# A change to a kernel

A Trainium2 kernel in raw Bass. Each change is traced through the code before it is run; then its result is given, and at the end why.

## The inputs

From the reference program:

~~~python
kernel_name = 'mk_seq_preln_d1_jaxref_r4_a006e2'
~~~

The reference program's inputs, by name, type and shape:

~~~text
L0_attn_x: float32 [2, 2048, 256]
L0_attn_wq: float32 [256, 256]
L0_attn_bq: float32 [256]
L0_attn_wk: float32 [256, 256]
L0_attn_bk: float32 [256]
L0_attn_wv: float32 [256, 256]
L0_attn_bv: float32 [256]
L0_attn_wo: float32 [256, 256]
L0_attn_bo: float32 [256]
L0_attn_w3d: float32 [3, 256]
L0_attn_b3d: float32 [3]
L0_ffn_gate_w: float32 [8, 256]
L0_ffn_gate_bias: float32 [8]
L0_ffn_w1: float32 [8, 256, 256]
L0_ffn_w3: float32 [8, 256, 256]
L0_ffn_w2: float32 [8, 256, 256]
L0_ffn_sw1: float32 [512, 256]
L0_ffn_sw3: float32 [512, 256]
L0_ffn_sw2: float32 [256, 512]
~~~

## The kernel

This version passes the check below. Parts that the changes do not touch are left out, as marked.

~~~python
import concourse.bass as bass
from concourse import mybir
from contextlib import ExitStack
P = 128
NB, S, D = 2, 2048, 256
NT = NB * S // P
TB = S // P
GT = 4
GB = TB // GT
KC = D // P
NX, TOPK = 8, 2
XW = D + NX
# ... lines 13 to 24 left out
NE = 8
# ... lines 26 to 52 left out
def attention_and_experts(nc, x, wv, bv, woT, bo, w3dT, b3d, gateT, gate_bias, wT, sw13T, sw2T, out):
# ... lines 54 to 59 left out
    outer = ExitStack()
    X = outer.enter_context(nc.sbuf_tensor("X", [P, NT, XW], f32))
    st1 = outer.enter_context(nc.sbuf_tensor("st1", [P, NT, 6], f32))
    mv1 = outer.enter_context(nc.sbuf_tensor("mv1", [P, NT, 2], f32))
    ident = outer.enter_context(nc.sbuf_tensor("ident", [P, P], f32))
    eps_col = outer.enter_context(nc.sbuf_tensor("eps_col", [P, 1], f32))
    std1 = outer.enter_context(nc.sbuf_tensor("std1", [P, NT], f32))
    rstd1 = outer.enter_context(nc.sbuf_tensor("rstd1", [P, NT], f32))
    table = outer.enter_context(nc.sbuf_tensor("table", [P, 1], f32))
    before = outer.enter_context(nc.sbuf_tensor("before", [P, P], bf16))
    ones_b = outer.enter_context(nc.sbuf_tensor("ones_b", [P, P], bf16))
    one8 = outer.enter_context(nc.sbuf_tensor("one8", [P, NX], f32))
    keep = outer.enter_context(nc.sbuf_tensor("keep", [P, NX, NT], f32))
    rank = outer.enter_context(nc.sbuf_tensor("rank", [P, NX], f32))
    tile_id = outer.enter_context(nc.sbuf_tensor("tile_id", [P, NSLOT], f32))
    gbias = outer.enter_context(nc.sbuf_tensor("gbias", [P, NX], f32))
    with ExitStack() as first:
        XT_hi = first.enter_context(nc.sbuf_tensor("XT_hi", [P, 2, KC, GT * P], f32r))
        XT_lo = first.enter_context(nc.sbuf_tensor("XT_lo", [P, 2, KC, GT * P], f32r))
    with ExitStack() as first:
        QT = first.enter_context(nc.sbuf_tensor("QT", [P, S], f32r))
        KTh = first.enter_context(nc.sbuf_tensor("KTh", [P, S], f32r))
        KTl = first.enter_context(nc.sbuf_tensor("KTl", [P, S], f32r))
    def whole_and_low(name, shape):
        with nc.sbuf_tensor(name + "_raw", shape, f32) as raw:
            pass
        return raw, outer.enter_context(nc.sbuf_tensor(name + "_lo", shape, f32r))
    sw13_hi = outer.enter_context(nc.sbuf_tensor("sw13_hi", [P, KC, 2 * NS], f32r))
    sw13_raw, sw13_lo = whole_and_low("sw13", [P, KC, 2 * NS])
    sw2_hi = outer.enter_context(nc.sbuf_tensor("sw2_hi", [P, MC, D], f32r))
    sw2_raw, sw2_lo = whole_and_low("sw2", [P, MC, D])
    with ExitStack() as first:
        XN = first.enter_context(nc.sbuf_tensor("XN2", [P, 2, GT, D], f32))
        XT2_hi = first.enter_context(nc.sbuf_tensor("XT2_hi", [P, 2, KC, GT * P], f32r))
        XT2_lo = first.enter_context(nc.sbuf_tensor("XT2_lo", [P, 2, KC, GT * P], f32r))
    with ExitStack() as first:
        def of_choice(name, shape, dt=f32):
            return first.enter_context(nc.sbuf_tensor(name, shape, dt))
        of_choice("ahead_of_choice", [P, N_AT])
        logit = of_choice("logit", [P, NT, NX])
        score = of_choice("score", [P, NT, NX])
        pick = [of_choice(f"pick{k}", [P, NT, NX]) for k in range(TOPK)]
        tmp = of_choice("tmp", [P, NT, NX])
        biased = of_choice("biased", [P, NT, NX])
# ... lines 104 to 114 stand in the diff
        wst = sb("wst", [P, KC, 6])
        wmv = sb("wmv", [P, KC, 2])
        M_hi = sb("M_hi", [P, KC, MW], f32r)
        M_lo = sb("M_lo", [P, KC, MW], f32r)
        bv_col = sb("bv_col", [P, 2, KC])
        bo_all = sb("bo_all", [P, D])
        b3_all = sb("b3_all", [P, 3])
        shift = sb("shift", [P, XW])
        w3_sq = sb("w3_sq", [P, KC, 3])
        reach = sb("reach", [P, 3])
        most = sb("most", [P, 2])
        part = sb("part", [P, 2])
        blank = sb("blank", [P, RW])
        no_row = sb("no_row", [P, NSLOT])
        one_zero = sb("one_zero", [P, TB, 2])
        st = sb("st", [P, TB, 6])
        mv = sb("mv", [P, TB, 2])
        std = sb("std", [P, TB])
        rstd = sb("rstd", [P, TB])
        VO = sb("VO", [P, TB, VW], f32r)
        pos = sb("pos", [P, TB, 3])
        pmax = sb("pmax", [P, 1])
        pbits = sb("pbits", [P, 1], i32)
        magic = sb("magic", [P, 1])
        hsum = sb("hsum", [P, TB, 3])
        l = sb("l", [P, TB, 3])
        terms = sb("terms", [P, TB, 9])
        t3 = sb("t3", [P, TB, 3])
        t3b = sb("t3b", [P, TB, 3])
        nrm = sb("nrm", [P, TB, 2])
        nrm2 = sb("nrm2", [P, TB, 2, 2])
        rden = sb("rden", [P, GT])
        with ExitStack() as first:
            def early(name, shape):
                return first.enter_context(nc.sbuf_tensor(name, shape, f32))
            wv_raw = early("wv_raw", [P, KC, D])
            woT_raw = early("woT_raw", [P, KC, D])
            FQ = early("FQ", [P, TB, P // KR, KR])
            FK = early("FK", [P, TB, P // KR, KR])
            wo_raw = early("wo_raw", [P, KC, D])
            bv_all = early("bv_all", [P, 2, KC, P])
# ... lines 156 to 162 stand in the diff
        wo_ps, w3_ps, wog_ps = bank[2], bank[3][:, 0:PW], bank[3][:, 16:16 + KC * NX]
        P_ps = bank[4][:, 0:GT * PW].rearrange("p (t c) -> p t c", t=GT)
        F_ps = bank[4:8]
        O_ps = (bank[4:8], bank[0:4])
        Q_ps = bank[0:4]
        N_ps = bank[4:8]
        s_x = [sem(f"s_x_group{g}") for g in range(GB)]
        s_zero = sem("s_zero")
        s_wv = sem("s_wv")
        s_wo = sem("s_wo")
        s_w3 = sem("s_w3")
        s_bcol = sem("s_bcol")
        s_b3 = sem("s_b3")
        s_bo = sem("s_bo")
        s_wst = sem("s_wst")
        s_wmv = sem("s_wmv")
        s_wot = sem("s_wot")
        s_wor = sem("s_wor")
        s_wog = sem("s_wog")
        s_wogr = sem("s_wogr")
        s_xg = sem("s_xg")
        s_st1 = sem("s_st1")
        s_mv1 = sem("s_mv1")
        s_xn0 = sem("s_xn0")
        s_t0 = sem("s_t0")
        s_h0 = sem("s_h0")
# ... lines 189 to 194 stand in the diff
        s_re = sem("s_re")
        s_ex0 = sem("s_ex0")
        s_const2 = sem("s_const2")
        s_wc = sem("s_wc")
        s_w3m = sem("s_w3m")
        s_w3c = sem("s_w3c")
        s_Mps = sem("s_Mps")
        s_const = sem("s_const")
        s_cps = sem("s_cps")
        s_bv = sem("s_bv")
        s_shift = sem("s_shift")
        s_xc = sem("s_xc")
        s_chi = sem("s_chi")
        s_M = sem("s_M")
        s_st = sem("s_st")
        s_mv = sem("s_mv")
        s_std = sem("s_std")
        s_rstd = sem("s_rstd")
        s_T = sem("s_T")
        s_xth = sem("s_xth")
        s_xtl = sem("s_xtl")
        s_vps = [sem(f"s_vps{i}") for i in range(2)]
        s_pps = sem("s_pps")
        s_voh = sem("s_voh")
        s_pos = sem("s_pos")
# ... lines 220 to 223 left out
        s_w3q = sem("s_w3q")
        s_rps = sem("s_rps")
        s_reach = sem("s_reach")
        s_part = sem("s_part")
        s_magic = sem("s_magic")
        s_fka = sem("s_fka")
        s_ft = sem("s_ft")
        s_fr = sem("s_fr")
        s_frd = sem("s_frd")
        s_q = sem("s_q")
        s_e2 = sem("s_e2")
        s_diag = sem("s_diag")
        s_dist = sem("s_dist")
        s_exp = sem("s_exp")
        s_eh = sem("s_eh")
        s_eh_act = sem("s_eh_act")
        s_el = sem("s_el")
        s_eb = sem("s_eb")
        s_acc = sem("s_acc")
        s_rd = sem("s_rd")
        s_x1 = sem("s_x1")
        def shared_piece(w):
            n = 2 * KC
            if w < n:
# ... lines 248 to 254 stand in the diff
            q0 = max(P * kt, GT * P * Q)
            w = GT * P * (Q + 1) - q0
            at = off(kt) + q0 - P * kt
            return E[:, at:at + w], q0, w
        blocks = [(Q, kt) for Q in range(GB) for kt in range(GT * Q + GT)]
        NBLK = len(blocks)
        halves = [range(0, GB // 2), range(GB // 2, GB)]
        sq_blocks = [(Q, kt) for half in halves for kt in range(GT * half[-1] + GT)
                     for Q in range(max(kt // GT, half[0]), half[-1] + 1)]
        N_HI_POOL = blocks.index((halves[1][0], 0))
        AHEAD = 3
        N_STAT = NBLK - 6 - TB
        N_EX0 = 21
        NROW = sum(GT * half[-1] + GT for half in halves)
        TURNS = [("Q", 0), ("K", 0), ("Q", 1), ("K", 1), ("Q", 2), ("Q", 3), ("K", 2), ("K", 3)]
        N_FIRST = 3
        BY_DVE = (0, 2)
        def copied_by_act(n):
            return sum(2 if TURNS[m][0] == "K" else 1 for m in range(n) if m not in BY_DVE)
        def copied_by_dve(n):
            return sum(m in BY_DVE for m in range(n))
        def columns(g):
            return slice(g * GT * P, (g + 1) * GT * P)
        def row_of(half, kt):
            q0, q1 = max(P * kt, GT * P * half[0]), GT * P * (half[-1] + 1)
            return E[:, off(kt) + q0 - P * kt:off(kt) + q1 - P * kt]
        @block.sync
        def _(sp):
            for b in range(NB):
                for g in range(GB):
                    n = b * GB + g
                    if b > 0:
                        sp.wait_ge(s_x[g], 16 * b)
                    sp.dma_start(X[:, n * GT:(n + 1) * GT, 0:D], x_v[:, n * GT:(n + 1) * GT, :]).then_inc(s_x[g], 16)
            sp.dma_start(gbias[:, :], gate_bias.rearrange("(a n) -> a n", a=1).to_broadcast([P, NX]))\
              .then_inc(s_gate, 16)
            sp.wait_ge(s_const, 11)
            for i in range(0, NSLOT, 9):
                w = min(9, NSLOT - i)
                sp.dma_start(xs_p[:, i:i + w, :], blank[:, :].unsqueeze(1).to_broadcast([P, w, RW]))\
                  .then_inc(s_zero, 16)
            sp.wait_ge(s_zero, 128)
            sp.dma_start(xs_p[:, :, HOME:HOME + 1], no_row[:, :].unsqueeze(2), allow_slow_non_contiguous=True)\
              .then_inc(s_zero, 16)
            sp.wait_ge(s_zero, 144)
            sp.wait_ge(s_q, NB * NBLK)
            sp.dma_start(sw13_raw[:, :, :], sw13T.rearrange("(c p) n -> p c n", p=P)).then_inc(s_w[0], 16)
            sp.dma_start(sw2_raw[:, :, :], sw2T.rearrange("(c p) n -> p c n", p=P)).then_inc(s_w[1], 16)
        @block.gpsimd
        def _(pool):
# ... lines 305 to 318 left out
            for b in range(NB):
                if b > 0:
                    pool.wait_ge(s_eb, b * NBLK + NE)
# ... lines 322 to 338 left out
                def diagonal(kt):
                    blk = E[:, off(kt):off(kt) + P]
                    pool.wait_ge(s_e2, b * NBLK + sq_blocks.index((kt // GT, kt)) + 1 + NQ)
# ... lines 342 to 346 left out
                def high_part(n):
                    blk, _, w = block_of(*blocks[n])
                    pool.wait_ge(s_exp, b * NBLK + n + 1)
                    pool.wait_ge(s_eb, b * NBLK + n + 1)
                    pool.tensor_copy(E_hi[:, n % NE, 0:w], blk).then_inc(s_eh, 1)
# ... lines 352 to 377 left out
                for n in range(NE):
# ... lines 379 to 381 left out
                for n in range(NE, N_HI_POOL):
# ... lines 383 to 396 left out
        @block.scalar
        def _(act):
# ... lines 399 to 409 left out
            for b in range(NB):
# ... lines 411 to 414 left out
                def group_hi(g):
                    for c in range(KC):
                        act.wait_ge(s_T, KC * (b * GB + g) + c + 1)
                        act.activation(XT_hi[:, g % 2, c, :], T_ps[g % 2][c][:, :], ACT.Copy).then_inc(s_xth, 1)
# ... lines 419 to 434 left out
                for g in range(GB):
# ... lines 436 to 440 left out
                    if b == 0 and g == 1:
                        act.wait_ge(s_cps, 1)
                        act.wait_ge(s_rps, 1)
                        act.activation(shift[:, :], bank[6][:, 0:XW], ACT.Copy).then_inc(s_c, 1)
# ... lines 445 to 482 left out
                def high_part(n):
                    blk, _, w = block_of(*blocks[n])
                    act.wait_ge(s_exp, b * NBLK + n + 1)
                    act.wait_ge(s_eb, b * NBLK + n + 1)
                    act.activation(E_hi[:, n % NE, 0:w], blk, ACT.Copy).then_inc(s_eh_act, 1)
                def shared_hi(w):
                    raw, hi, _ = shared_piece(w)
                    act.wait_ge(s_w[w // (2 * KC)], 16)
                    act.activation(hi, raw, ACT.Copy).then_inc(s_shi, 1)
                rows = n = 0
                for half in halves:
                    for kt in range(GT * half[-1] + GT):
# ... lines 495 to 497 left out
                        act.wait_ge(s_e2, b * NBLK + sq_blocks.index((half[-1], kt)) + 1 + NQ)
# ... lines 499 to 501 left out
                    if b + 1 == NB and rows == NROW:
                        act.wait_ge(s_mv1, TB)
# ... lines 504 to 506 left out
                    for Q in half:
                        for kt in range(GT * Q + GT):
                            blk = block_of(Q, kt)[0]
                            act.activation(blk, blk, ACT.Exp, scale=-SCALE).then_inc(s_exp, 1)
                            if n - AHEAD >= N_HI_POOL:
                                high_part(n - AHEAD)
                            if b + 1 == NB and n == N_EX0:
                                act.wait_ge(s_re, 3)
                                act.activation(tmp[:, 0:TB, :], logit[:, 0:TB, :], ACT.Exp).then_inc(s_ex0, 1)
                            if b + 1 == NB and n >= NBLK - AHEAD:
                                shared_hi(n - (NBLK - AHEAD))
                            n += 1
                for n in range(NBLK - AHEAD, NBLK):
                    high_part(n)
                    if b + 1 == NB:
                        shared_hi(n - NBLK + 2 * AHEAD)
            act.activation(table[:, :], eps_col[:, :], ACT.Sqrt)
            for G in range(2):
                for c in range(KC):
                    act.wait_ge(s_t0, KC * G + c + 1)
                    act.activation(XT2_hi[:, G, c, :], N_ps[KC * G + c][:, :], ACT.Copy).then_inc(s_h0, 1)
        @block.vector
        def _(dve):
# ... lines 530 to 532 left out
            dve.sem_inc(s_x1, 2 * GT)
# ... lines 534 to 553 left out
            def aggregate(t):
                dve.wait_ge(s_st1, t + 1)
                dve.bn_aggr(mv1[:, t, :], st1[:, t, :]).then_inc(s_mv1, 1)
            def group_lo(b, g):
                for c in range(KC):
                    dve.wait_ge(s_xth, KC * (b * GB + g) + c + 1)
                    dve.tensor_tensor(XT_lo[:, g % 2, c, :], T_ps[g % 2][c][:, :],
                                      XT_hi[:, g % 2, c, :].bitcast(f32), ALU.subtract).then_inc(s_xtl, 1)
# ... lines 562 to 569 left out
            for c in range(KC):
                dve.wait_ge(s_wmv, c + 1)
                dve.tensor_scalar(wv_raw[:, c, :], wv_raw[:, c, :], wmv[:, c, 0:1], None, ALU.subtract)\
# ... lines 573 to 578 left out
            dve.tensor_tensor(w3_raw[:, :, :], w3_raw[:, :, :],
                              w3_ps.unsqueeze(1).to_broadcast([P, KC, PW]), ALU.subtract).then_inc(s_w3c, 1)
# ... lines 581 to 584 left out
            dve.tensor_tensor(M_lo[:, :, XW:MW], w3_raw[:, :, :], M_hi[:, :, XW:MW].bitcast(f32), ALU.subtract)\
# ... lines 586 to 589 left out
            for c in range(KC):
                dve.wait_ge(s_chi, c + 1)
                dve.tensor_tensor(M_lo[:, c, 0:XW], M_ps[c][:, 0:XW], M_hi[:, c, 0:XW].bitcast(f32), ALU.subtract)\
# ... lines 593 to 608 left out
            for b in range(NB):
                def value_lo(g, j):
                    t = g * GT + j
                    dve.wait_ge(s_voh, b * TB + t + 1)
                    dve.scalar_tensor_tensor(out=VO[:, t, XW + 2:VW], in0=V_ps[j][:, 0:XW], scalar=rstd[:, t:t + 1],
                                             in1=VO[:, t, 0:XW].bitcast(f32), op0=ALU.mult,
                                             op1=ALU.subtract).then_inc(s_vol, 1)
# ... lines 616 to 654 left out
                put(dve.tensor_scalar(h, hsum[:, :, :], magic[:, 0:1], None, ALU.subtract))
                assert step[0] == N_H
                after(2)
                put(dve.tensor_tensor(l[:, :, :], pos[:, :, :], h, ALU.subtract))
# ... lines 659 to 665 left out
                put(dve.tensor_tensor(ll, l[:, :, :], lh, ALU.subtract))
# ... lines 667 to 680 left out
                put(dve.tensor_tensor(nrm2[:, :, :, 1], nrm[:, :, :], nrm2[:, :, :, 0], ALU.subtract))
# ... lines 682 to 692 left out
                def split_lo(n):
# ... lines 694 to 696 left out
                    else:
                        dve.wait_ge(s_eh_act, (b + 1) * (NBLK - N_HI_POOL) + n + 1 - NBLK)
                    dve.tensor_tensor(E_lo[:, n % NE, 0:w], blk, E_hi[:, n % NE, 0:w].bitcast(f32),
                                      ALU.subtract).then_inc(s_el, 1)
                if b + 1 == NB:
                    aggregate(TB - 1)
                for n, (Q, kt) in enumerate(sq_blocks):
                    blk, _, w = block_of(Q, kt)
                    if n >= NBLK - N_LO:
                        split_lo(n - (NBLK - N_LO))
                    dve.wait_ge(s_q, b * NBLK + n + 1)
                    dve.tensor_scalar(blk, Q_ps[n % NQ][:, 0:w], 0.0, None, ALU.max).then_inc(s_e2, 1)
                def finish(Q, j):
# ... lines 710 to 713 left out
                    else:
                        dve.wait_ge(s_eb, b * NBLK + blocks.index((Q, GT * Q + j)) + 1 + NE)
# ... lines 716 to 720 left out
                    dve.scalar_tensor_tensor(out=wide_tile(X, t), in0=O_ps[Q % 2][j][:, 0:XW], scalar=rden[:, j:j + 1],
                                             in1=wide_tile(X, t), op0=ALU.mult, op1=ALU.add).then_inc(s_x1, 1)
                    dve.wait_ge(s_x1, t + 1 + 2 * GT)
# ... lines 724 to 741 left out
                def choice_of_batch0(n):
# ... lines 743 to 748 left out
                    if n == 17:
                        done(dve.tensor_reduce(red[:, 0:TB], L, AX.X, ALU.max))
                        done(dve.tensor_tensor(L, L, over_e(red), ALU.subtract))
# ... lines 752 to 759 left out
                        done(dve.tensor_tensor(BI, SC, over_t(gbias), ALU.add))
                    if n == 23:
                        highest(0)
                    if n == 27:
                        first_of(0)
                    if n == 28:
                        done(dve.tensor_tensor(PK[0], over_t(rank), over_e(red2), ALU.is_equal))
                        done(dve.tensor_scalar(X[:, 0:TB, FIRST], red2[:, 0:TB], -1.0, float(NX), ALU.mult, ALU.add))
                        done(dve.scalar_tensor_tensor(out=BI, in0=PK[0], scalar=-3.0e38, in1=BI,
                                                      op0=ALU.mult, op1=ALU.add))
                    if n == 29:
                        highest(1)
                    if n == 30:
                        first_of(1)
                    if n == 31:
                        done(dve.tensor_tensor(PK[1], over_t(rank), over_e(red2), ALU.is_equal))
                        done(dve.tensor_tensor(CH, PK[0], PK[1], ALU.add))
                    if n == 32:
                        done(dve.tensor_tensor(TM, PK[1], SC, ALU.mult))
                        done(dve.tensor_reduce(X[:, 0:TB, W1], TM, AX.X, ALU.add))
                    if n == 33:
                        done(dve.tensor_tensor(TM, PK[0], SC, ALU.mult))
                        done(dve.tensor_reduce(X[:, 0:TB, DW], TM, AX.X, ALU.add))
                    if n == 34:
                        done(dve.tensor_tensor(X[:, 0:TB, DW], X[:, 0:TB, DW], X[:, 0:TB, W1], ALU.subtract))
# ... lines 785 to 791 stand in the diff
                                          ALU.subtract, ALU.mult).then_inc(s_xn0, 1)
                def turned_lo(G):
# ... lines 794 to 800 stand in the diff
                        split_lo(n)
                    if b + 1 == NB:
                        choice_of_batch0(n)
                        if n >= NBLK - AHEAD:
                            shared_lo(n - (NBLK - AHEAD))
                        if n == NBLK - 4:
                            group_xn(0)
                    if b + 1 < NB and 0 <= n - N_STAT <= TB:
                        statistics(b + 1, n - N_STAT)
                    if Q > 0 and kt < GT - 1:
                        finish(Q - 1, kt)
                        if kt == GT - 2:
                            finish(Q - 1, kt + 1)
                if b + 1 == NB:
                    group_xn(1)
                    for w in range(AHEAD, 2 * AHEAD):
                        shared_lo(w)
                    turned_lo(0)
                for j in range(GT):
                    finish(GB - 1, j)
                    if b + 1 < NB and j == 1:
                        group_lo(b + 1, 0)
                    if b + 1 == NB and j == 1:
                        turned_lo(1)
                if b + 1 < NB:
                    over_std(b + 1, 0, GB)
            aggregate(NT - 1)
        @block.tensor
        def _(pe):
            pe.sem_inc(s_eb, NE)
            pe.wait_ge(s_const, 11)
            def group_transpose(b, g):
                G = b * GB + g
                pe.wait_ge(s_x[g], 16 * b + 16)
                for c in range(KC):
                    pe.wait_ge(s_xtl, KC * G + c + 1)
                    for j in range(GT):
                        mm = pe.transpose(T_ps[g % 2][c][:, j * P:(j + 1) * P],
                                          X[:, G * GT + j, c * P:(c + 1) * P], ident[:, :])
                    mm.then_inc(s_T, 1)
            def positions(b):
# ... lines 842 to 844 left out
                for j in range(GT):
                    tok = slice(j * P, (j + 1) * P)
                    for c in range(KC):
                        hi, lo = XT_hi[:, g % 2, c, tok], XT_lo[:, g % 2, c, tok]
                        pe.matmul(P_ps[:, j, :], hi, M_hi[:, c, XW:MW], start=(c == 0), stop=False)
                        pe.matmul(P_ps[:, j, :], hi, M_lo[:, c, XW:MW], start=False, stop=False)
                        mm = pe.matmul(P_ps[:, j, :], lo, M_hi[:, c, XW:MW], start=False, stop=(c == KC - 1))
                mm.then_inc(s_pps, 1)
            def values(b, g, tiles):
                G = b * GB + g
                pe.wait_ge(s_xtl, KC * G + 3 * KC)
                for j in tiles:
# ... lines 857 to 860 left out
                    for c in range(KC):
                        hi, lo = XT_hi[:, g % 2, c, tok], XT_lo[:, g % 2, c, tok]
                        pe.matmul(out, hi, M_hi[:, c, 0:w], start=(c == 0), stop=False)
                        pe.matmul(out, hi, M_lo[:, c, 0:w], start=False, stop=False)
                        mm = pe.matmul(out, lo, M_hi[:, c, 0:w], start=False, stop=(c == KC - 1))
# ... lines 866 to 911 left out
            for b in range(NB):
                for g in range(GB):
# ... lines 914 to 927 left out
                    elif g == 0:
                        group_transpose(b, 1)
                        for j in range(GT):
                            pe.wait_ge(s_x1, b * TB + GT + j + 1)
# ... lines 932 to 956 left out
                for n, (Q, kt) in enumerate(sq_blocks):
# ... lines 958 to 962 left out
                    pe.wait_ge(s_e2, b * NBLK + n + 1)
# ... lines 964 to 969 left out
                for n, (Q, kt) in enumerate(blocks):
                    if b + 1 < NB and n == NBLK - 1:
                        pe.wait_ge(s_x1, b * TB + 2 * GT + GT * (GB - 1))
                        group_transpose(b + 1, 0)
                    if b + 1 == NB and n in (NBLK - 6, NBLK - 3):
                        G = 0 if n == NBLK - 6 else 1
                        pe.wait_ge(s_x1, b * TB + 2 * GT + GT * (GB - 1))
                        pe.wait_ge(s_xn0, GT * G + GT)
                        for c in range(KC):
                            for j in range(GT):
                                mm = pe.transpose(N_ps[KC * G + c][:, j * P:(j + 1) * P],
                                                  XN[:, G, j, c * P:(c + 1) * P], ident[:, :])
                            mm.then_inc(s_t0, 1)
                    pe.wait_ge(s_el, b * NBLK + n + 1)
                    if (Q, kt) == (1, 0):
                        pe.wait_ge(s_e2, (b + 1) * NBLK + NQ)
                    q0 = max(kt, GT * Q)
                    for qt in range(q0, GT * Q + GT):
                        j = qt - GT * Q
                        if kt == 0:
                            pe.wait_ge(s_x1, b * TB + GT * Q + j + 1)
                        cols = slice((qt - q0) * P, (qt - q0 + 1) * P)
                        pe.matmul(O_ps[Q % 2][j][:, 0:XW + 2], E_hi[:, n % NE, cols], VO[:, kt, 0:XW + 2],
                                  start=(kt == 0), stop=False)
                        pe.matmul(O_ps[Q % 2][j][:, 0:XW], E_hi[:, n % NE, cols], VO[:, kt, XW + 2:VW],
                                  start=False, stop=False)
                        mm = pe.matmul(O_ps[Q % 2][j][:, 0:XW + 2], E_lo[:, n % NE, cols], VO[:, kt, 0:XW + 2],
                                       start=False, stop=(kt == qt))
                        if kt == qt and j < GT - 1:
                            mm.then_inc(s_acc, 1)
                    mm.then_inc(s_eb, 1)
    with ExitStack() as ctx:
# ... lines 1002 to 1008 stand in the diff
            first.enter_context(nc.sbuf_tensor("rows_turned", [P, 3, 2 * KC * GT * P], f32))
            sg = first.enter_context(nc.sbuf_tensor("sg", [P, 2, GT * P], f32))
            h_hi = first.enter_context(nc.sbuf_tensor("h_hi", [P, 2, GT * P], f32r))
            with nc.sbuf_tensor("hf", [P, 2, GT * P], f32) as hf:
                pass
            h_lo = first.enter_context(nc.sbuf_tensor("h_lo", [P, 2, GT * P], f32r))
        XS = sb("XS", [P, 4, RW])
        XSN = sb("XSN", [P, 2, D])
        sr = sb("sr", [P, 2, D])
        hr = sb("hr", [P, 2, D])
        is_first = sb("is_first", [P, NSLOT])
        back = sb("back", [P, NSLOT])
        home = sb("home", [P, NSLOT])
        by_weight = sb("by_weight", [P, NSLOT])
        sb("rest", [P, 3272])
        sb("rest1", [P, 2 * GT * P])
        hT_hi = sb("hT_hi", [P, 2, KC, P], f32r)
        hT_lo = sb("hT_lo", [P, 2, KC, P], f32r)
        XST_hi = sb("XST_hi", [P, 2, KC, P], f32r)
        XST_lo = sb("XST_lo", [P, 2, KC, P], f32r)
        with nc.sbuf_tensor("ZT0", [P, GT, D], f32) as ZT0:
            pass
        ZT = [ZT0]
        YS = sb("YS", [P, NYS, D])
        slot_e = sb("slot_e", [P, NT, NX])
        total = sb("total", [P, NX, NT])
        upto = sb("upto", [P, NX, NT])
        passed = sb("passed", [P, NSLOT, NX])
        to_row = sb("to_row", [P, NSLOT], u32)
        slot = [sb(f"slot{k}", [P, NT], u32) for k in range(TOPK)]
        n_i = sb("n_i", [P, NX], i32)
        n_j = sb("n_j", [P, NX], i32)
        n_f = sb("n_f", [P, NX])
        ends = sb("ends", [P, NX])
        base = sb("base", [P, NX])
        which = sb("which", [P, NSLOT])
        expert = sb("expert", [P, NSLOT], i32)
        with nc.sbuf_tensor("W_hi", [P, KC, NX, 3 * D], f32r) as W_hi:
            with nc.sbuf_tensor("W_raw", [P, KC, NX, 3 * D], f32) as W_raw:
                pass
            with nc.sbuf_tensor("W_lo", [P, KC, NX, 3 * D], f32r) as W_lo:
                pass
        YG = sb("YG", [P, NT, TOPK, D])
# ... lines 1052 to 1061 stand in the diff
        s_xn = sem("f_xn")
        s_T = sem("f_T")
        s_xth = sem("f_xth")
        s_xtl = sem("f_xtl")
        s_g = sem("f_g")
        s_u = sem("f_u")
        s_sg = sem("f_sg")
        s_hf = sem("f_hf")
        s_hh = sem("f_hh")
        s_hl = sem("f_hl")
        s_hu = sem("f_hu")
        s_z = sem("f_z")
        s_zf = sem("f_zf")
        s_za = sem("f_za")
        s_r = sem("f_r")
        s_ex = sem("f_ex")
        s_cnt = sem("f_cnt")
        s_slot = sem("f_slot")
        s_sc = [sem(f"f_sc{g}") for g in range(NG)]
        s_cols = sem("f_cols")
        s_sel = sem("f_sel")
        s_sn = sem("f_sn")
        s_wr = sem("f_wr")
        s_wrh = sem("f_wrh")
        s_wrl = sem("f_wrl")
# ... lines 1087 to 1096 left out
        s_s2 = sem("f_s2")
        s_ys = sem("f_ys")
        s_yst = [sem(f"f_yst{i}") for i in range(NYS)]
        s_yg = [sem(f"f_yg{g}") for g in range(NG)]
        s_meta = sem("f_meta")
        s_mt = sem("f_mt")
        s_y = sem("f_y")
        s_yy = sem("f_yy")
        s_out = sem("f_out")
        N_XTL = KC
        LATE = NSLOT - 4
        N_TURNED = 2
        N_EARLY = 4
        HALF = 6
        def place(G):
            return G % 2 if G < HALF else (G - HALF + 1) % 2
        def rows_of(G):
            return XN_next[:, :, :] if G == HALF else XN[:, place(G), :, :]
        def rows_ahead(n):
            return {2: [0], 3: [1]}.get(n - MC * HALF, [])
        def rows_behind(n):
            return {4: [2], 5: [3], 6: [4], 7: [5]}.get(n - MC * HALF, [])
        def pairs_ahead(n):
            return {5: [3], 6: [4], 7: [5]}.get(n - MC * HALF, [])
        def pairs_behind(n):
# ... lines 1122 to 1130 stand in the diff
            sp.wait_ge(s_T, KC * HALF)
            for g in range(NG):
                sp.wait_ge(s_sc[g], 16 * TOPK * GT)
            for k in range(4):
                sp.dma_start(XS[:, k, :], xs_p[:, k, :]).then_inc(s_xs[k], 16)
            for i in range(4, NSLOT):
                sp.wait_ge(s_sn, i - 3)
                sp.wait_ge(s_mt, 2 * (i - 3))
                sp.dma_start(XS[:, i % 4, :], xs_p[:, i, :]).then_inc(s_xs[i % 4], 16)
            for v in range(NYS):
                sp.wait_ge(s_yst[v], rows_back(v))
            for g in range(NG):
                for k in range(TOPK):
                    sp.dma_start(YG[:, g * GT:(g + 1) * GT, k, :],
                                 ys_p[:, k * NT + g * GT:k * NT + (g + 1) * GT, :]).then_inc(s_yg[g], 16)
            for g in range(NG):
                for t in range(g * GT, g * GT + GT):
                    if g < NG - 1:
                        sp.wait_ge(s_y, t + 1)
                    else:
                        sp.wait_ge(s_zf, 2 * g + (t - g * GT) // 2 + 1)
                    sp.dma_start(out_v[:, t, :], X[:, t, 0:D]).then_inc(s_out, 16)
            sp.wait_ge(s_out, 16 * NT)
        @block.gpsimd
        def _(pool):
# ... lines 1156 to 1173 left out
                    pool.wait_ge(s_sc[t // GT - 2], 16 * TOPK * GT)
                for k in range(TOPK):
                    scatter(t, k)
            def meta_of(i):
                row = XS[:, i % 4, :]
                pool.wait_ge(s_xs[i % 4], 16 * (i // 4) + 16)
                pool.wait_ge(s_sel, 2 * i + 2)
                pool.tensor_tensor(home[:, i:i + 1], back[:, i:i + 1], row[:, HOME:HOME + 1], ALU.add).then_inc(s_meta, 1)
                pool.tensor_tensor(by_weight[:, i:i + 1], is_first[:, i:i + 1], row[:, DW:DW + 1], ALU.mult)\
                    .then_inc(s_meta, 1)
                pool.wait_ge(s_meta, 2 * i + 2)
                pool.tensor_copy(to_row[:, i:i + 1], home[:, i:i + 1]).then_inc(s_mt, 1)
                pool.tensor_tensor(by_weight[:, i:i + 1], by_weight[:, i:i + 1], row[:, W1:W1 + 1], ALU.add)\
                    .then_inc(s_mt, 1)
            pool.wait_ge(s_slot, 3)
            for i in range(3):
                meta_of(i)
            for i in range(NSLOT):
                if i + 3 < NSLOT:
                    meta_of(i + 3)
                pool.wait_ge(s_mt, 2 * i + 2)
                pool.wait_ge(s_ys, i + 3)
                pool.indirect_dma_start(out=ys, out_offset=bass.IndirectOffsetOnAxis(ap=to_row[:, i:i + 1], axis=0),
                                        in_=YS[:, i % NYS, :], in_offset=None).then_inc(s_yst[i % NYS], 16)
        @block.scalar
# ... lines 1199 to 1204 stand in the diff
                for c in range(KC):
                    act.wait_ge(s_T, KC * G + c + 1)
                    act.activation(XT_hi[:, place(G), c, :], T_ps[c][:, :], ACT.Copy).then_inc(s_xth, 1)
            def gate_silu(n):
                act.wait_ge(s_g, n + 1)
                if n >= 2:
                    act.wait_ge(s_hf, n - 1)
                act.activation(sg[:, n % 2, :], G_ps[n % 2][:, :], ACT.Silu).then_inc(s_sg, 1)
            def chunk_hi(n):
                act.wait_ge(s_hf, n + 1)
                if n >= 2:
                    act.wait_ge(s_hu, n - 1)
                act.activation(h_hi[:, n % 2, :], hf[:, n % 2, :], ACT.Copy).then_inc(s_hh, 1)
            def shared(groups):
                for G in groups:
                    for n in range(MC * G, MC * G + MC):
                        gate_silu(n)
                        chunk_hi(n)
                        if n % MC == 2 and G + 1 in groups and G + 1 >= N_TURNED:
                            group_hi(G + 1)
                        w = n - MC
                        if w == 0:
                            act.wait_ge(s_wr, 16 * NX)
                        if 0 <= w < KC * NX:
                            act.activation(W_hi[:, w % KC, w // KC, :], W_raw[:, w % KC, w // KC, :],
# ... lines 1230 to 1233 left out
            def hidden_hi(i, v):
                act.wait_ge(s_hT, i + 1)
                act.activation(hT_hi[:, v, :, :], HT_ps[v][:, 0:D].rearrange("p (c n) -> p c n", c=KC), ACT.Copy)\
                   .then_inc(s_hTh, 1)
            def silu(i, v):
                act.wait_ge(s_s1, i + 1)
                act.activation(sr[:, v, :], S_ps[v][:, 0:D], ACT.Silu).then_inc(s_sr, 1)
            def tokens_hi(i, v):
                act.wait_ge(s_xsT, i + 1)
                act.activation(XST_hi[:, v, :, :], XT_ps[v][:, 0:D].rearrange("p (c n) -> p c n", c=KC), ACT.Copy)\
                   .then_inc(s_xsh, 1)
            def output(i, v):
# ... lines 1246 to 1249 left out
                act.activation(YS[:, i % NYS, :], Y_ps[v][:, 0:D], ACT.Copy, scale=by_weight[:, i:i + 1])\
# ... lines 1251 to 1263 left out
        @block.vector
        def _(dve):
# ... lines 1266 to 1270 left out
            def normalised(out, t):
                return dve.tensor_scalar(out, tile_of(X, t), flat(mv[:, bass.ds(t, 1), 0:1]), rstd[:, bass.ds(t, 1)],
                                         ALU.subtract, ALU.mult)
# ... lines 1274 to 1276 left out
            def group_lo(G):
                for c in range(KC):
                    dve.wait_ge(s_xth, KC * G + c + 1)
                    dve.tensor_tensor(XT_lo[:, place(G), c, :], T_ps[c][:, :], XT_hi[:, place(G), c, :].bitcast(f32),
                                      ALU.subtract).then_inc(s_xtl, 1)
            def hidden_whole(n):
# ... lines 1283 to 1286 left out
                dve.tensor_tensor(hf[:, n % 2, :], U_ps[n % 2][:, :], sg[:, n % 2, :], ALU.mult).then_inc(s_hf, 1)
            def hidden_low(n):
                dve.wait_ge(s_hh, n + 1)
                dve.tensor_tensor(h_lo[:, n % 2, :], hf[:, n % 2, :], h_hi[:, n % 2, :].bitcast(f32),
                                  ALU.subtract).then_inc(s_hl, 1)
# ... lines 1292 to 1308 left out
            done(dve.tensor_tensor(L, L, over_e(red), ALU.subtract))
# ... lines 1310 to 1336 left out
            done(dve.tensor_tensor(X[:, TB:NT, DW], X[:, TB:NT, DW], X[:, TB:NT, W1], ALU.subtract))
# ... lines 1338 to 1349 left out
            done(dve.tensor_tensor(base[:, :], ends[:, :], n_f[:, :], ALU.subtract))
# ... lines 1351 to 1382 left out
            def add_shared(G, z):
# ... lines 1384 to 1387 left out
                if G < N_ASIDE:
                    dve.tensor_copy(ZT[G][:, 2 * z:2 * z + 2, :], Z_ps[z][:, :].rearrange("p (t n) -> p t n", t=2))\
# ... lines 1390 to 1393 left out
                dve.tensor_tensor(xz, xz, Z_ps[z][:, :].rearrange("p (t n) -> p t n", t=2), ALU.add).then_inc(s_zf, 1)
# ... lines 1395 to 1400 left out
            def shared(groups):
                for G in groups:
                    for n in range(MC * G, MC * G + MC):
# ... lines 1404 to 1419 left out
                        if 0 <= w < KC * NX:
                            dve.wait_ge(s_wrh, w + 1)
                            dve.tensor_tensor(W_lo[:, w % KC, w // KC, :], W_raw[:, w % KC, w // KC, :],
                                              W_hi[:, w % KC, w // KC, :].bitcast(f32), ALU.subtract)\
# ... lines 1424 to 1441 left out
            def hidden_lo(i, v):
                dve.wait_ge(s_hTh, i + 1)
                dve.tensor_tensor(hT_lo[:, v, :, :], HT_ps[v][:, 0:D].rearrange("p (c n) -> p c n", c=KC),
                                  hT_hi[:, v, :, :].bitcast(f32), ALU.subtract).then_inc(s_hTl, 1)
            def hidden(i, v):
                dve.wait_ge(s_sr, i + 1)
                dve.tensor_tensor(hr[:, v, :], S_ps[v][:, D:2 * D], sr[:, v, :], ALU.mult).then_inc(s_hr, 1)
            def slot_rows(i):
# ... lines 1450 to 1453 left out
                dve.tensor_scalar(XSN[:, i % 2, :], row[:, 0:D], row[:, MEAN:MEAN + 1], row[:, RSTD:RSTD + 1],
                                  ALU.subtract, ALU.mult).then_inc(s_sn, 1)
# ... lines 1456 to 1459 left out
            def tokens_lo(i, v):
                dve.wait_ge(s_xsh, i + 1)
                dve.tensor_tensor(XST_lo[:, v, :, :], XT_ps[v][:, 0:D].rearrange("p (c n) -> p c n", c=KC),
                                  XST_hi[:, v, :, :].bitcast(f32), ALU.subtract).then_inc(s_xsl, 1)
# ... lines 1464 to 1480 left out
        @block.tensor
        def _(pe):
# ... lines 1483 to 1486 left out
            def group_transpose(G):
                pe.wait_ge(s_xn, GT * G + GT)
                for c in range(KC):
                    pe.wait_ge(s_xtl, N_XTL + KC * (G - 1) + c + 1)
                    for j in range(GT):
                        mm = pe.transpose(T_ps[c][:, j * P:(j + 1) * P], rows_of(G)[:, j, c * P:(c + 1) * P],
                                          ident[:, :])
                    mm.then_inc(s_T, 1)
            def products(n):
# ... lines 1496 to 1499 left out
                for w, bk, s_ready in ((0, G_ps, s_g), (NS, U_ps, s_u)):
# ... lines 1501 to 1505 left out
            def outputs(n):
                G, m = n // MC, n % MC
                pe.wait_ge(s_hl, n + 1)
                for j in range(GT):
# ... lines 1510 to 1512 left out
                    mm = three(Z_ps[j // 2][:, (j % 2) * D:(j % 2 + 1) * D], h_hi[:, n % 2, tok],
# ... lines 1514 to 1520 left out
                    for n in range(MC * G, MC * G + MC):
                        if n not in ahead:
                            products(n)
                        if n == 2:
                            counts()
                        if n == MC * HALF + 1:
                            pe.wait_ge(s_ys, NSLOT + 2)
                        if n > MC * groups[0]:
                            outputs(n - 1)
                        if n == MC * NG - 1:
                            routed_rows(NG - 1)
                        if n % MC == 2 and G + 1 in groups and G + 1 >= N_TURNED:
                            if G + 1 == N_TURNED:
                                pe.wait_ge(s_slot, 1)
                            group_transpose(G + 1)
                outputs(MC * groups[-1] + MC - 1)
            def routed_rows(G):
                pe.wait_ge(s_yg[G], 16 * TOPK)
                for j in range(GT):
                    for k in range(TOPK):
                        pe.matmul(Z_ps[j // 2][:, (j % 2) * D:(j % 2 + 1) * D], ident[:, :], YG[:, G * GT + j, k, :],
                                  start=False, stop=False, skip_group_check=True)
            def counts():
                pe.wait_ge(s_r, N_CHOSEN)
                rhs = chosen[:, :, :].rearrange("p t e -> p (t e)")
# ... lines 1546 to 1553 stand in the diff
            pe.wait_ge(s_zf, 2 * HALF)
            expert_reg = [pe.alloc_register(f"expert{q}") for q in range(4)]
            def load_expert(i, q):
                pe.reg_load(expert_reg[q], expert[0:1, bass.ds(i, 1)])
            def weights(e, lo, hi):
                return [[w[:, c, bass.ds(e, 1), lo:hi].rearrange("p a n -> p (a n)") for w in (W_hi, W_lo)]
                        for c in range(KC)]
            def transpose_tokens(i, v, slot4, k4):
                pe.wait_ge(s_sn, i + 1)
                pe.wait_ge(s_xsl, i + 1)
                for c in range(KC):
                    mm = pe.transpose(XT_ps[v][:, c * P:(c + 1) * P], XSN[:, i % 2, c * P:(c + 1) * P], ident[:, :])
                mm.then_inc(s_xsT, 1)
            def gate_up(i, v, q):
                w = weights(pe.snap(expert_reg[q], min_val=0, max_val=NX - 1), 0, 2 * D)
                pe.wait_ge(s_xsl, i + 3)
                pe.wait_ge(s_hr, i + 1)
                for c in range(KC):
                    mm = three(S_ps[v][:, :], XST_hi[:, v, c, :], XST_lo[:, v, c, :], w[c][0], w[c][1],
                               c == 0, c == KC - 1)
                mm.then_inc(s_s1, 1)
            def transpose_hidden(i, v):
                pe.wait_ge(s_hr, i + 3)
                pe.wait_ge(s_hTl, i + 1)
                for c in range(KC):
                    mm = pe.transpose(HT_ps[v][:, c * P:(c + 1) * P], hr[:, v, c * P:(c + 1) * P], ident[:, :])
                mm.then_inc(s_hT, 1)
            def down(i, v, q):
# ... lines 1582 to 1584 left out
                for c in range(KC):
                    mm = three(Y_ps[v][:, 0:D], hT_hi[:, v, c, :], hT_lo[:, v, c, :], w[c][0], w[c][1],
# ... lines 1587 to 1603 left out
    outer.close()
def kernel(**inputs):
# ... lines 1606 to 1623 left out
    args.append(nc.dram_tensor("out_0_dram", (NB, S, D), f32, kind="ExternalOutput").ap())
# ... lines 1625 to 1627 left out
~~~

## The check

Each version is built for the chip and then run in the instruction-level simulator with its race detector on. The run must end, and the outputs must be finite and agree with the reference within bounds. A version can fail by a data race, a semaphore race, a deadlock, NaN or inf, wrong values, a read of memory that it has not written, or a refusal by the build. The simulator fills memory that was never written with NaN and refuses most reads of bytes that still belong to an earlier tile.

## Change 1, to the kernel above

~~~diff
--- before.py
+++ after.py
@@ -104,11 +104,13 @@
         chosen = of_choice("chosen", [P, NT, NX], bf16)
         red = of_choice("red", [P, NT])
         red2 = of_choice("red2", [P, NT])
+    bank = [outer.enter_context(nc.psum_tensor(f"bank{i}", [P, 512], f32)) for i in range(8)]
+    block = outer.enter_context(nc.Block())
     with ExitStack() as ctx:
         def sb(name, shape, dt=f32):
             return ctx.enter_context(nc.sbuf_tensor(name, shape, dt))
         def sem(name):
-            return ctx.enter_context(nc.semaphore(name))
+            return outer.enter_context(nc.semaphore(name))
         E = sb("E", [P, TRI])
         w3_raw = sb("w3_raw", [P, KC, PW])
         mean_of = sb("mean_of", [P, P])
@@ -156,7 +158,6 @@
             WoG = early("WoG", [P, KC, NX])
         E_hi = sb("E_hi", [P, NE, 512], f32r)
         E_lo = sb("E_lo", [P, NE, 512], f32r)
-        bank = [ctx.enter_context(nc.psum_tensor(f"a_bank{i}", [P, 512], f32)) for i in range(8)]
         T_ps, V_ps = (bank[4:6], bank[6:8]), bank[0:4]
         M_ps = bank[0:2]
         c_ps, g_ps, reach_ps = bank[6][:, 0:D], bank[6][:, D:XW], bank[6][:, XW:XW + 3]
@@ -189,6 +190,8 @@
         s_lgc = sem("s_lgc")
         s_w = [sem(f"s_w{k}") for k in range(2)]
         s_shi = sem("s_shi")
+        s_slo = sem("s_slo")
+        s_l0 = sem("s_l0")
         s_gate = sem("s_gate")
         s_std0 = sem("s_std0")
         s_rstd0 = sem("s_rstd0")
@@ -248,7 +251,6 @@
                 return [T[:, w // 2, (w % 2) * NS:(w % 2 + 1) * NS] for T in (sw13_raw, sw13_hi, sw13_lo)]
             tiles = slice((w - n) * MC // 2, (w - n + 1) * MC // 2)
             return [T[:, tiles, :] for T in (sw2_raw, sw2_hi, sw2_lo)]
-        block = ctx.enter_context(nc.Block())
         def off(kt):
             return sum(S - P * k for k in range(kt))
         def block_of(Q, kt):
@@ -785,7 +787,7 @@
                 def shared_lo(w):
                     raw, hi, lo = shared_piece(w)
                     dve.wait_ge(s_shi, w + 1)
-                    dve.tensor_tensor(lo, raw, hi.bitcast(f32), ALU.subtract)
+                    dve.tensor_tensor(lo, raw, hi.bitcast(f32), ALU.subtract).then_inc(s_slo, 1)
                 def group_xn(G):
                     for t in range(G * GT, G * GT + GT):
                         dve.tensor_scalar(XN[:, G, t % GT, :], tile_of(X, t), mv1[:, t, 0:1], rstd1[:, t:t + 1],
@@ -794,7 +796,7 @@
                     for c in range(KC):
                         dve.wait_ge(s_h0, KC * G + c + 1)
                         dve.tensor_tensor(XT2_lo[:, G, c, :], N_ps[KC * G + c][:, :],
-                                          XT2_hi[:, G, c, :].bitcast(f32), ALU.subtract)
+                                          XT2_hi[:, G, c, :].bitcast(f32), ALU.subtract).then_inc(s_l0, 1)
                 dve.wait_ge(s_lgc, b + 1)
                 for n, (Q, kt) in enumerate(blocks):
                     if n >= N_LO:
@@ -1002,7 +1004,7 @@
         def sb(name, shape, dt=f32):
             return ctx.enter_context(nc.sbuf_tensor(name, shape, dt))
         def sem(name):
-            return ctx.enter_context(nc.semaphore(name))
+            return outer.enter_context(nc.semaphore(name))
         mv, std, rstd = mv1, std1, rstd1
         XT_hi, XT_lo = XT2_hi, XT2_lo
         with ExitStack() as first:
@@ -1052,10 +1054,9 @@
         sb("W_rest", [P, 2 * KC * NX * 3 * D - NT * TOPK * D])
         ZT.append(sb("ZT1", [P, GT, D]))
         XN_next = ZT[1]
-        bank = [ctx.enter_context(nc.psum_tensor(f"bank{i}", [P, 512], f32)) for i in range(8)]
         C_ps = (bank[1][:, 0:NT * NX], bank[1][:, NT * NX:2 * NT * NX])
-        T_ps, G_ps, U_ps, Z_ps = bank[0:2], bank[2:4], bank[4:6], bank[6:8]
-        XT_ps, S_ps, HT_ps, Y_ps = bank[0:2], bank[2:4], bank[4:6], bank[6:8]
+        T_ps, Z_ps, G_ps, U_ps = bank[0:2], bank[2:4], bank[4:6], bank[6:8]
+        XT_ps, Y_ps, HT_ps, S_ps = bank[0:2], bank[2:4], bank[4:6], bank[6:8]
         s_home = sem("f_home")
         s_std = sem("f_std")
         s_rstd = sem("f_rstd")
@@ -1122,9 +1123,10 @@
             return {1: [0], 2: [1], 3: [2]}.get(n - MC * HALF, [])
         def rows_back(v):
             return 16 * len(range(v, NSLOT, NYS))
-        block = ctx.enter_context(nc.Block())
         @block.sync
         def _(sp):
+            sp.wait_ge(s_eb, NB * NBLK + NE)
+            sp.wait_ge(s_x1, NB * TB + 2 * GT)
             for e in range(NX):
                 sp.dma_start(W_raw[:, :, e, :], wT[e, :, :].rearrange("(c p) n -> p c n", p=P))\
                   .then_inc(s_wr, 16)
@@ -1199,6 +1201,7 @@
         def _(act):
             act.sem_inc(s_ys, 2)
             act.sem_inc(s_xth, N_TURNED * KC)
+            act.wait_ge(s_mv1, NT)
             act.activation(std[:, TB:NT], mv[:, TB:NT, 1], ACT.Sqrt, bias=eps_col[:, 0:1]).then_inc(s_std, 1)
             act.activation(table[:, :], eps_col[:, :], ACT.Exp)
             def group_hi(G):
@@ -1546,8 +1549,11 @@
                 pe.matmul(C_ps[0], before[:, :], rhs, start=True, stop=True)
                 pe.matmul(C_ps[1], ones_b[:, :], rhs, start=True, stop=True).then_inc(s_cnt, 1)
             pe.sem_inc(s_T, N_TURNED * KC)
+            pe.wait_ge(s_slo, 2 * AHEAD)
+            pe.wait_ge(s_l0, 2 * KC)
             products(0)
             products(1)
+            pe.wait_ge(s_x1, NB * TB + 2 * GT)
             shared(range(HALF), (0, 1))
             pe.wait_ge(s_slot, 3)
             pe.wait_ge(s_wrl, KC * NX)
~~~

### Trace

1. Hunks in order.
 - H1: `bank` and the only `block` move to `outer`. Phase 1 semaphores go to `outer`.
 - H2: `a_bank` is removed.
 - H3: `s_slo` and `s_l0` are new.
 - H4: the phase 1 `Block` entry inside `ctx` is removed.
 - H5: `shared_lo` increments `s_slo`.
 - H6: `turned_lo` increments `s_l0`.
 - H7: phase 2 semaphores go to `outer`.
 - H8: the second bank set is gone. Z_ps/Y_ps become banks 2-3, G_ps/HT_ps 4-5, U_ps/S_ps 6-7. T_ps/XT_ps stay at 0-1.
 - H9: the second `Block` is gone. SP waits for `s_eb` and `s_x1`.
 - H10: ACT waits for `s_mv1`.
 - H11: PE waits for `s_slo` and `s_l0`, then `products(0)` and `products(1)`, then `s_x1`.

2. What the removed block boundary ordered: every phase 1 access before every phase 2 access, on SBUF, PSUM and DRAM. Each phase 2 engine needs its replacement from a wait. `ctx` of phase 1 still closes, so E, VO, E_hi and E_lo share bytes with phase 2 buffers.

3. Counts of the new waits.
 - `s_eb`: `pe.sem_inc(s_eb, NE)` gives 8. Blocks per batch are 4+8+12+16 = 40, so two batches give 80. The total is 88 = NB*NBLK+NE.
 - `s_x1`: 2*GT = 8 at the start plus 32 tiles = 40 = NB*TB+2*GT.
 - `s_mv1`: one per tile, the last from `aggregate(NT - 1)`, giving 32 = NT.
 - `s_slo`: w = 0..2 in the loop (`n >= NBLK - AHEAD`) and 3..5 after it, giving 6 = 2*AHEAD.
 - `s_l0`: two calls of KC = 2, giving 4 = 2*KC.
 Each threshold equals its full total, so none can be met early and none is out of reach.

4. Is there a cycle among them? PE reaches the waits after its last `s_eb`. DVE then needs only `s_shi`, `s_h0`, `s_eb`, `s_x1` and `s_st1` on the printed lines, all from phase 1 work. ACT ends phase 1 with the `s_h0` copies, which need `s_t0` from PE at n=34 and n=37. No phase 1 instruction waits for phase 2, so there is no deadlock here.

5. PSUM at `products(0)` and `products(1)`, before the `s_x1` wait. They write G_ps and U_ps, banks 4-7. Phase 1 used those banks last as N_ps. ACT reads each bank, then DVE reads it after `dve.wait_ge(s_h0, ...)`. `s_l0` at 4 therefore covers both readers. Their earlier use as O_ps[0] (Q=2) was drained by the `s_x1` wait before the transposes. The DVE `finish(3, j)` still running reads O_ps[1], banks 0-3. With the old map G_ps would have been banks 2-3 and would have collided with it. The new map removes that overlap.

6. Banks 0-3 next. `outputs` writes Z_ps (2-3), `counts` writes bank 1 and `group_transpose` writes 0-1. All come after `pe.wait_ge(s_x1, 40)`. The last `s_x1` belongs to the instruction that reads O_ps[1][3], and earlier tiles precede it through the `dve.wait_ge(s_x1, ...)` in each `finish`.

7. Operands of `products(0)`: sw13_hi/lo and XT2_hi/lo. The hi pieces precede the lo pieces through `s_shi` and `s_h0`, and the lo pieces are covered by `s_slo` and `s_l0`. sw2 pieces w = 4, 5 are counted too. All are written before the read.

8. SP writes W_raw over phase 1 bytes. Could PE still read E_hi or VO there? `s_eb` at 88 is on PE's last matmul, and matmuls complete in program order. Could E_hi still be written by Pool or ACT? Each `high_part` precedes its `s_el`, which precedes its `s_eb`. After `s_x1` at 40, DVE's printed remainder is aggregation into mv1, which is in `outer`. SP's own reads of blank and no_row ended at `s_zero` 144. The load is ordered.

9. ACT writes. Its first goes to std1 (`outer`) after mv1 is complete. Then sg sits 6144 words past the start of E (3*2048 for rows_turned), inside E row 3, which spans 5760..7424. The DVE reads of it end before `s_mv1` reaches 32. ACT's own exps were consumed by that chain, and Pool's copies are consumed through `s_eh`. h_hi follows `s_hf`, later still.

10. DVE writes hf and the batch 1 choice data after its last `finish`, which waits for the final `s_eb`, so PE has left VO, E_hi and E_lo. ACT's phase 1 reads of E precede that through `s_eh_act`. A same-engine question remains: phase 2 DVE reading mv1 written by `aggregate(NT - 1)`. A VectorE read-after-write needs a semaphore, as the Trainium skill states under "VectorE: DVE Perf Modes". Normalisation uses rstd, and ACT's sqrt follows `s_mv1` at 32, so a wait on `s_std` would cover it. The lines 1266-1270 and 1292-1308 that decide any earlier mean read are left out.

11. DRAM: SP zeroes xs and Pool scatters into it. Does anything replace the barrier? SP passes `s_zero` 144 before it loads sw13. The chain then runs `s_w`, `s_shi`, `s_slo`, PE, `counts`, `s_cnt`, slot numbers, scatter. Pool's wait before the first scatter is in lines 1156-1173, left out, but a scatter needs slot indices that come only after `counts`.

12. The bank map at the turn to routed rows. `outputs` of the last chunk waits for `s_hl`, behind `s_hf`, so U_ps (now S_ps) and G_ps (now HT_ps) are read out. Z_ps becomes Y_ps, guarded by `pe.wait_ge(s_zf, 2 * HALF)`. On the way back, `pe.wait_ge(s_ys, NSLOT + 2)` precedes `outputs(MC*HALF)`. G_ps and U_ps have swapped roles against S_ps and HT_ps. If the first late `products` follows the last `down`, which needs the transposed hidden rows, both readers are done. Lines 1587-1603 that place it are left out. One `products` call writes both G and U, so waits ahead of the call would cover either assignment.

13. Semaphores: about 85 in phase 1 and about 65-75 in phase 2, against the 256 on the core, of which some are reserved. They share no ids, so nothing needs to be cleared between users, and the phase 2 `sem_inc` seeds land on fresh ones. PSUM: one set of 8 banks of 2 KiB, exactly full. SBUF stacks are unchanged.

14. Rebinding `s_T`, `XT_hi`, `T_ps` and `mv` later in the function would matter only if bodies of the block were traced at its exit. The Trainium skill does not say, and the verdict does not rest on it.

15. Weighing: no printed line gives a fault. The riskiest new access is `products(0)` and `products(1)` writing banks 4-7 while DVE still finishes the last tiles; `pe.wait_ge(s_l0, 2 * KC)` closes it. Remaining risk is in the unprinted Pool and DVE openings and the routed tail. A pass is expected.

Verdict before the run: it passes the check (chance of passing: 77 in 100).

### Result

The version passed the check. It also gave the right result on a Trainium2 chip.

## Why change 1 passed

A near version failed with a data race:

~~~text
RaceCondition: Single-core race (core 0)
WRITE(W_raw) without proper synchronization with prior op READ(rden) which is DVE instruction #515, but this WRITE is only synchronized with DVE instructions through #507. The current op is SDMA packets on HWDGE queue of SP (qSPDynamicHW) engines 0,1,2,3,4,5,6,7,8,9,10,11,12,13,14,15 (#25 on engine 0).
[cut]
~~~

From that version to this one:

~~~diff
--- before.py
+++ after.py
@@ -1127,4 +1127,5 @@
         def _(sp):
             sp.wait_ge(s_eb, NB * NBLK + NE)
+            sp.wait_ge(s_x1, NB * TB + 2 * GT)
             for e in range(NX):
                 sp.dma_start(W_raw[:, :, e, :], wT[e, :, :].rearrange("(c p) n -> p c n", p=P))\
~~~

With the second `nc.Block()` gone, nothing orders one engine's phase 2 work after another engine's phase 1 work except waits. SP's load of `W_raw` needs such a wait, because `W_raw` lands on bytes that the closed phase 1 `ctx` held. `sp.wait_ge(s_eb, NB * NBLK + NE)` waits for 2*40+8 = 88, the last increment on PE. It covers PE's last matmul, but DVE's last `finish` consumes that matmul's result and so runs after that point. Each `finish` reads `O_ps` and `rden[:, j:j + 1]` and increments `s_x1`.

The near version had only the `s_eb` wait. Its message names the pair: the DMA write of `W_raw` against the read of `rden` by DVE instruction #515, with order only through #507. The one differing line, `sp.wait_ge(s_x1, NB * TB + 2 * GT)`, asks for 2*16+8 = 40. The seed is 8 and there are 32 tiles, so 40 is met only when the last reader of `rden` has completed.

PE needs the same care in PSUM. `products(0)` and `products(1)` run before its own `s_x1` wait, but `G_ps` and `U_ps` are now banks 4-7. `pe.wait_ge(s_l0, 2 * KC)` waits out DVE's last reads there, while `finish` still reads banks 0-3. Versions without the `s_l0` wait or the new bank map: not run. The rule, that bytes reused with no block boundary between need a wait (or an explicit drain) covering the last reader and the last writer on every engine, comes from the code and the message.

The trace in hindsight. The forecast was right. Step 8 decided it: the `W_raw` load is ordered only once `s_x1` stands at 40. It asked about `E_hi` and `VO` and did not name `rden`, the buffer in the near version's message, but it closed the load on the right line. Steps 5 and 6 closed the PSUM side.

Steps 10, 11 and 12 rested partly on left-out lines: the early mean read, Pool's first scatter and the late `products`. Step 8 also relied on DVE's "printed remainder". The pass settles these doubts for the simulator, and the chip run gave the right result.

To carry over. When a block boundary between two phases is replaced by semaphore waits, list for each reused byte range the last reader and the last writer on every engine, and check that the new writer waits on counts which cover them. A wait on PE's last matmul does not cover the DVE instructions that consume its result.
